# A change to a kernel

A Trainium2 kernel in Tile for eight cores. Each change is traced through the code before it is run; then its result is given, and at the end why.

## The inputs

From the reference program:

~~~python
kernel_name = 'mk_seq_preln_d1_jaxref_r4_f66671'
~~~

The reference program's inputs, by name, type and shape, before any split over the cores:

~~~text
L0_attn_x: bfloat16 [2, 2048, 256]
L0_attn_Wq: bfloat16 [256, 256]
L0_attn_bq: bfloat16 [256]
L0_attn_Wk: bfloat16 [256, 256]
L0_attn_bk: bfloat16 [256]
L0_attn_Wv: bfloat16 [256, 256]
L0_attn_bv: bfloat16 [256]
L0_attn_Wo: bfloat16 [256, 256]
L0_attn_bo: bfloat16 [256]
L0_ffn_w_gate: bfloat16 [704, 256]
L0_ffn_w_up: bfloat16 [704, 256]
L0_ffn_w_down: bfloat16 [256, 704]
~~~

## The kernel

This version passes the check below.

~~~python
import math
import numpy as np
import ml_dtypes
import concourse.bass as bass
import concourse.tile as tile
from concourse import mybir
from concourse.libnrt import get_dma_mask_from_physical, logical_to_physical_core_id
BF = mybir.dt.bfloat16
F32 = mybir.dt.float32
I32 = mybir.dt.int32
I16 = mybir.dt.int16
OP = mybir.AluOpType
AF = mybir.ActivationFunctionType
AX = mybir.AxisListType
POOL = mybir.EngineType.Pool
T = 2048
D = 256
NB = 4
GROUP8 = [list(range(8))]
def input_shard_spec():
    return {
        "L0_attn_x": ("core_a", None, None),
        "L0_attn_Wq": (("core_b", "hbm"), None),
        "L0_attn_Wk": (("core_b", "hbm"), None),
        "L0_attn_Wv": (("core_b", "hbm"), None),
        "L0_attn_bq": (("core_b", "hbm"),),
        "L0_attn_bk": (("core_b", "hbm"),),
        "L0_attn_bv": (("core_b", "hbm"),),
        "L0_ffn_w_gate": (("core_a", "core_b", "hbm"), None),
        "L0_ffn_w_up": (("core_a", "core_b", "hbm"), None),
        "L0_ffn_w_down": (("core_a", "core_b", "hbm"), None),
    }
def _consts():
    bf = ml_dtypes.bfloat16
    ident = np.eye(128, dtype=np.float32)
    perm = np.zeros((128, 128), np.float32)
    fold = np.zeros((128, 128), np.float32)
    for h in range(4):
        for r in range(16):
            perm[h * 16 + r, 32 * h + r] = 1.0
            if r < 8:
                perm[h * 16 + r + 8, 32 * h + 16 + r] = -1.0
            else:
                perm[h * 16 + r - 8, 32 * h + 16 + r] = 1.0
            fold[32 * h + r, 32 * h + r] = 1.0
            fold[32 * h + 16 + r, 32 * h + r] = 1.0
    hb = np.zeros((128, 4), np.float32)
    for i in range(64):
        hb[i, i // 16] = 1.0 / 16
    cb = np.concatenate([ident, perm, fold, hb], axis=1).astype(bf)
    pos = np.arange(1, T + 1, dtype=np.float64)
    theta = 2500.0 ** (-2.0 * np.arange(8) / 16)
    rope = np.zeros((128, T), np.float64)
    for h in range(4):
        for r in range(16):
            rope[32 * h + r] = np.cos(pos * theta[r % 8])
            rope[32 * h + 16 + r] = np.sin(pos * theta[r % 8])
    g = -4 * 0.55 * np.sqrt(2 * np.log(pos)) / 3
    cf = np.zeros((128, 20), np.float32)
    cf[:, :16] = g.reshape(16, 128).T
    cf[16::32, 16] = 1.0
    cf[:, 17] = -0.5
    return cb, rope.astype(bf), cf
def kernel(tc, ins, outs):
    nc = tc.nc
    out = outs[0]
    x = ins["L0_attn_x"]
    cb_np, rope_np, cf_np = _consts()
    cb_d = nc.inline_tensor(cb_np, name="cb")
    rope_d = nc.inline_tensor(rope_np, name="rope")
    cf_d = nc.inline_tensor(cf_np, name="cf")
    pid = nc.sync.partition_id()
    tok0 = (pid & 3) * 128
    with (
        tc.sbuf_pool(name="const", bufs=1) as cp,
        tc.sbuf_pool(name="work", bufs=2) as wp,
        tc.sbuf_pool(name="pp", bufs=4) as pp,
        tc.psum_pool(name="psS", bufs=2) as psS,
        tc.psum_pool(name="psO", bufs=1) as psO,
        tc.psum_pool(name="psM", bufs=2) as psM,
    ):
        cb = cp.tile([128, 388], BF, name="cb_s")
        rope = cp.tile([128, T], BF, name="rope_s")
        cf = cp.tile([128, 20], F32, name="cf_s")
        xt = [cp.tile([128, 4, D], BF, name=f"xt{j}") for j in range(NB)]
        xres = cp.tile([128, NB, D], BF, name="xres")
        wnat = cp.tile([64, 3, D], BF, name="wnat")
        brow = cp.tile([1, 128], BF, name="brow")
        bcol = cp.tile([64, 2], BF, name="bcol")
        bo_r = cp.tile([1, D], BF, name="bo_r")
        wo_n = cp.tile([128, 2, 256], BF, name="wo_n")
        wo_p = cp.tile([128, 2, 512], BF, name="wo_p")
        wt = cp.tile([128, 688], BF, name="wt")
        ones = cp.tile([128, 128], BF, name="ones")
        ct = cp.tile([128, 16, 128], BF, name="ct")
        vx = [cp.tile([128, 4, 4, 32], BF, name=f"vx{j}") for j in range(NB)]
        qT = [cp.tile([128, 512], BF, name=f"qT{j}") for j in range(NB)]
        kT = [cp.tile([128, 512], BF, name=f"kT{j}") for j in range(NB)]
        yall = [cp.tile([128, 4, 128], BF, name=f"yall{j}") for j in range(NB)]
        oall = [cp.tile([128, 8, D], BF, name=f"oall{j}") for j in range(NB)]
        wall = cp.tile([128, 8, 608], BF, name="wall")
        piece = cp.tile([128, 608], BF, name="piece")
        ident = cb[:, 0:128]
        perm = cb[0:64, 128:256]
        fold = cb[:, 256:384]
        hb = cb[0:64, 384:388]
        nhalf = cf[:, 17:18]
        def xblk(j):
            return x[0, j * 512 : (j + 1) * 512, :].rearrange("(t p) f -> p t f", p=128)
        nc.sync.dma_start(out=xt[0][:], in_=xblk(0))
        nc.scalar.dma_start(out=cb[:], in_=cb_d[:])
        for i, n in enumerate(("q", "k", "v")):
            nc.scalar.dma_start(out=wnat[:, i, :], in_=ins[f"L0_attn_W{n}"][:, :])
        nc.sync.dma_start(out=rope[:, 0:512], in_=rope_d[:, 0:512])
        nc.sync.dma_start(out=cf[:], in_=cf_d[:])
        for i, n in enumerate(("q", "k")):
            nc.scalar.dma_start(
                out=bcol[:, i : i + 1], in_=ins[f"L0_attn_b{n}"][:].rearrange("(p o) -> p o", o=1)
            )
        nc.sync.dma_start(out=brow[:, 0:64], in_=ins["L0_attn_bv"][:].rearrange("(o p) -> o p", o=1))
        nc.sync.dma_start(out=brow[:, 64:128], in_=ins["L0_attn_bq"][:].rearrange("(o p) -> o p", o=1))
        nc.sync.dma_start(out=xt[1][:], in_=xblk(1))
        nc.vector.memset(wt[64:128, 0:512], 0.0)
        nc.sync.dma_start(out=wt[0:88, 0:256], in_=ins["L0_ffn_w_gate"][:, :])
        nc.sync.dma_start(out=wt[0:88, 256:512], in_=ins["L0_ffn_w_up"][:, :])
        nc.sync.dma_start(
            out=wt[:, 512:688], in_=ins["L0_ffn_w_down"][:, :].rearrange("r (c k) -> (r c) k", c=4)
        )
        nc.sync.dma_start(out=rope[:, 512:T], in_=rope_d[:, 512:T])
        nc.sync.dma_start(out=xt[2][:], in_=xblk(2))
        nc.sync.dma_start(out=xt[3][:], in_=xblk(3))
        nc.sync.dma_start(
            out=wo_n[:], in_=ins["L0_attn_Wo"][:, :].rearrange("(a p) f -> p a f", p=128)
        )
        nc.sync.dma_start(out=bo_r[:], in_=ins["L0_attn_bo"][:].rearrange("(o p) -> o p", o=1))
        for j in range(NB):
            nc.sync.dma_start(out=xres[:, j, :], in_=x[0, bass.ds(tok0 + j * 512, 128), :])
        nc.vector.memset(ones[:], 1.0)
        nc.gpsimd.memset(ct[:], 0.0)
        for j in range(NB):
            nc.gpsimd.memset(vx[j][:], 0.0)
            nc.gpsimd.memset(oall[j][:], 0.0)
        nc.gpsimd.memset(wo_p[:], 0.0)
        with tc.collective(
            replica_groups=GROUP8,
            shared_outs=[wall[:], *[t[:] for t in yall], *[t[:] for t in oall]],
            sems=1 + 2 * NB,
        ) as cc:
            wsem, ysem, osem = cc.sems[0], cc.sems[1 : 1 + NB], cc.sems[1 + NB :]
            wqk = cp.tile([128, 2, 2, 128], BF, name="wqk")
            wvq = cp.tile([128, 2, 128], BF, name="wvq")
            p1 = psM.tile([128, 2, 2, 128], F32, name="m")
            for i in range(2):
                for kt in range(2):
                    nc.tensor.matmul(
                        p1[:, i, kt, :], lhsT=wnat[:, i, kt * 128 : kt * 128 + 128], rhs=perm,
                        start=True, stop=True,
                    )
            nc.scalar.copy(out=wqk[:], in_=p1[:])
            p2 = psM.tile([128, 2, 2, 64], F32, name="m")
            for kt in range(2):
                for w, i in ((0, 2), (1, 0)):
                    nc.tensor.matmul(
                        p2[:, kt, w, :], lhsT=wnat[:, i, kt * 128 : kt * 128 + 128],
                        rhs=ident[0:64, 0:64], start=True, stop=True,
                    )
            nc.scalar.copy(out=wvq[:].rearrange("p k (w o) -> p k w o", w=2), in_=p2[:])
            kl1 = wp.tile([64, 1], F32, name="kl1")
            nc.vector.tensor_reduce(
                out=kl1[:], in_=wnat[:, 1, :], axis=AX.X, op=OP.add, apply_absolute_value=True
            )
            kab = wp.tile([64, 1], F32, name="kab")
            nc.vector.tensor_reduce(
                out=kab[:], in_=bcol[:, 1:2], axis=AX.X, op=OP.max, apply_absolute_value=True
            )
            kv = wp.tile([64, 1], BF, name="kv")
            nc.vector.scalar_tensor_tensor(
                out=kv[:], in0=kl1[:], scalar=1.2533 / 16, in1=kab[:], op0=OP.mult, op1=OP.add
            )
            p3 = psM.tile([128, 8], F32, name="m")
            for i in range(2):
                nc.tensor.matmul(p3[:, i : i + 1], lhsT=perm, rhs=bcol[:, i : i + 1], start=True, stop=True)
            nc.tensor.matmul(
                p3[:, 4:8], lhsT=kv[:, 0:1].to_broadcast([64, 128]), rhs=hb, start=True, stop=True
            )
            bext = cp.tile([128, 8], F32, name="bext")
            nc.vector.tensor_copy(out=bext[:, 0:2], in_=p3[:, 0:2])
            nc.vector.tensor_copy(out=bext[:, 4:8], in_=p3[:, 4:8])
            gk = cp.tile([128, 16, 4], F32, name="gk")
            nc.vector.tensor_tensor(
                out=gk[:],
                in0=cf[:, 0:16].unsqueeze(2).to_broadcast([128, 16, 4]),
                in1=bext[:, 4:8].unsqueeze(1).to_broadcast([128, 16, 4]),
                op=OP.mult,
            )
            def layernorm(src, n, xh, tag):
                st = wp.tile([128, n, 6], F32, name=f"st{tag}")
                mv = wp.tile([128, n, 2], F32, name=f"mv{tag}")
                for t in range(n):
                    nc.vector.bn_stats(out=st[:, t, :], in_=src[:, t, :])
                    nc.vector.bn_aggr(out=mv[:, t, :], in_=st[:, t, :])
                ve = wp.tile([128, n], F32, name=f"ve{tag}")
                nc.gpsimd.tensor_scalar(
                    out=ve[:], in0=mv[:, :, 1], scalar1=1e-5, scalar2=1.0, op0=OP.add, op1=OP.mult
                )
                rs = wp.tile([128, n], F32, name=f"rs{tag}")
                nc.gpsimd.tensor_tensor(
                    out=rs[:], in0=ve[:], in1=nhalf.to_broadcast([128, n]), op=OP.pow
                )
                for t in range(n):
                    nc.vector.tensor_scalar(
                        out=xh[:, t, :], in0=src[:, t, :], scalar1=mv[:, t, 0:1], scalar2=rs[:, t : t + 1],
                        op0=OP.subtract, op1=OP.mult,
                    )
            def project(j):
                xh = wp.tile([128, 4, D], BF, name="xh")
                layernorm(xt[j], 4, xh, "a")
                xT = wp.tile([128, 2, 512], BF, name="xT")
                pt = psM.tile([128, 2, 512], BF, name="m")
                for t in range(4):
                    for kt in range(2):
                        nc.tensor.transpose(
                            pt[:, kt, t * 128 : t * 128 + 128], xh[:, t, kt * 128 : kt * 128 + 128], ident
                        )
                if j == 0:
                    nc.scalar.copy(out=xT[:], in_=pt[:])
                else:
                    nc.vector.tensor_copy(out=xT[:], in_=pt[:])
                pv = psM.tile([128, 4, 128], F32, name="m")
                for t in range(4):
                    for kt in range(2):
                        nc.tensor.matmul(
                            pv[:, t, :], lhsT=xT[:, kt, t * 128 : t * 128 + 128], rhs=wvq[:, kt, :],
                            start=(kt == 0), stop=False,
                        )
                    nc.tensor.matmul(pv[:, t, :], lhsT=ones[0:1, :], rhs=brow[:], start=False, stop=True)
                nc.vector.tensor_copy(
                    out=vx[j][:, :, :, 0:16], in_=pv[:, :, 0:64].rearrange("p t (h d) -> p t h d", h=4)
                )
                qm = wp.tile([128, 4, 4], F32, name="qm")
                nc.vector.tensor_reduce(
                    out=qm[:], in_=pv[:, :, 64:128].rearrange("p t (h d) -> p t h d", h=4),
                    axis=AX.X, op=OP.max, apply_absolute_value=True,
                )
                nc.vector.tensor_tensor(
                    out=ct[:, 4 * j : 4 * j + 4, 16::32], in0=qm[:], in1=gk[:, 4 * j : 4 * j + 4, :], op=OP.mult
                )
                for i, dst in ((1, kT[j]), (0, qT[j])):
                    pq = psM.tile([128, 512], F32, name="m")
                    for kt in range(2):
                        nc.tensor.matmul(
                            pq[:], lhsT=wqk[:, i, kt, :], rhs=xT[:, kt, :], start=(kt == 0), stop=(kt == 1)
                        )
                    tr = wp.tile([128, 512], BF, name=f"tr{i}")
                    nc.vector.scalar_tensor_tensor(
                        out=tr[:], in0=pq[:], scalar=bext[:, i : i + 1], in1=rope[:, j * 512 : j * 512 + 512],
                        op0=OP.add, op1=OP.mult,
                    )
                    pf = psM.tile([128, 512], F32, name="m")
                    nc.tensor.matmul(pf[:], lhsT=fold, rhs=tr[:], start=True, stop=(i == 1))
                    if i == 0:
                        for t in range(4):
                            nc.tensor.matmul(
                                pf[:, t * 128 : t * 128 + 128], lhsT=ct[:, 4 * j + t, :], rhs=ident,
                                start=False, stop=(t == 3),
                            )
                        if j == 0:
                            nc.scalar.copy(out=dst[:], in_=pf[:])
                        else:
                            nc.vector.tensor_copy(out=dst[:], in_=pf[:])
                    else:
                        nc.vector.tensor_scalar(
                            out=dst[:], in0=pf[:], scalar1=cf[:, 16:17], scalar2=1.0, op0=OP.add, op1=OP.mult
                        )
            def attention(j):
                o = psO.tile([128, 512], F32, name="o")
                l = psO.tile([128, 512], F32, name="l")
                steps = [(kt, p) for kt in range(4 * j + 4) for p in range(2)]
                last = 4 * j + 3
                pend = []
                def scores(kt, p):
                    q0 = max(0, (kt - 4 * j) * 128)
                    s = psS.tile([128, 2, 512], F32, name="s")
                    for hh in range(2):
                        r = 32 * (2 * p + hh)
                        nc.tensor.matmul(
                            s[:, hh, q0:512],
                            lhsT=kT[kt // 4][r : r + 32, (kt % 4) * 128 : (kt % 4) * 128 + 128],
                            rhs=qT[j][r : r + 32, q0:512], start=True, stop=True, tile_position=(r, 0),
                        )
                    pr = pp.tile([128, 2, 512], BF, name="p")
                    nc.scalar.activation(out=pr[:, :, q0:512], in_=s[:, :, q0:512], func=AF.Exp, scale=0.25)
                    if kt >= 4 * j:
                        nc.gpsimd.affine_select(
                            out=pr[:, :, q0 : q0 + 128], in_=pr[:, :, q0 : q0 + 128],
                            pattern=[[0, 2], [1, 128]], compare_op=OP.is_ge, fill=0.0, base=0,
                            channel_multiplier=-1,
                        )
                    return kt, p, q0, pr
                def av(kt, p, q0, pr):
                    for dst, what in ((o, 0), (l, 1)):
                        for hh in range(2):
                            h = 2 * p + hh
                            r = 32 * h
                            lhsT = vx[kt // 4][:, kt % 4, h, :] if what == 0 else ones[:, 0:32]
                            nc.tensor.matmul(
                                dst[r : r + 32, q0:512], lhsT=lhsT, rhs=pr[:, hh, q0:512],
                                start=(kt == 0), stop=(kt == last), tile_position=(0, r),
                                skip_group_check=True,
                            )
                for st in steps:
                    pend.append(scores(*st))
                    if len(pend) > 2:
                        av(*pend.pop(0))
                for e in pend:
                    av(*e)
                rl = wp.tile([128, 512], F32, name="rl")
                nc.vector.reciprocal(out=rl[:], in_=l[:])
                yT = wp.tile([128, 512], BF, name="yT")
                nc.vector.tensor_tensor(out=yT[:], in0=o[:], in1=rl[:], op=OP.mult)
                return yT
            def targets(arm, ranks):
                res = []
                for r in ranks:
                    phys = logical_to_physical_core_id(arm.logical - arm.logical % 8 + r, arm.node_id_4)
                    res.append((phys % 8, get_dma_mask_from_physical(int(arm) % 128, phys)))
                return res
            def send_y(j, yT):
                for arm in tc.SwitchCoreId([POOL], n=128):
                    me = arm.logical % 8
                    b, g = me // 4, me % 4
                    tr = []
                    for s, (pnc, _) in enumerate(targets(arm, [4 * b + s for s in range(4)])):
                        tr.append(
                            bass.RemoteDMATransfer(
                                dma_engine_mask=0xF << (4 * ((s - g) % 4)),
                                src=yT[:, s * 128 : s * 128 + 128],
                                dst=bass.Dst(
                                    yall[j][:, g, :], rid=arm.pa.rid, pnc=pnc, write_sem=ysem[j].sem
                                ),
                            )
                        )
                    cc.remote_dma_fused(tr)
                cc.wait_inc(ysem[j], 16, acquire=[yall[j][:]])
            def send_o(j, ot):
                for arm in tc.SwitchCoreId([POOL], n=128):
                    me = arm.logical % 8
                    ((pnc, mask),) = targets(arm, [0])
                    cc.remote_dma(
                        oall[j][:, me, :], ot[:], remote_sem=osem[j], pid=pnc, routing_id=arm.pa.rid,
                        dma_engine_mask=mask,
                    )
                    if me == 0:
                        total = 0
                        for r in range(8):
                            pr = logical_to_physical_core_id(arm.logical + r, arm.node_id_4)
                            total += bin(get_dma_mask_from_physical(pr, int(arm) % 128)).count("1")
                        cc.wait_inc(osem[j], total, acquire=[oall[j][:]])
                for b in range(2):
                    eng = nc.sync
                    eng.dma_start(
                        out=out[b, j * 512 : j * 512 + 512, :].rearrange("(g p) f -> p g f", g=4),
                        in_=oall[j][:, 4 * b : 4 * b + 4, :],
                    )
            def quant_exact(src, nb, dst):
                v = src.rearrange("p (n e) -> p n e", e=16)
                am = wp.tile([128, nb], F32, name="wam")
                nc.vector.tensor_reduce(out=am[:], in_=v, axis=AX.X, op=OP.max, apply_absolute_value=True)
                sc = wp.tile([128, nb], F32, name="wsc")
                nc.vector.tensor_scalar(
                    out=sc[:], in0=am[:], scalar1=1.0 / 6, scalar2=1e-12, op0=OP.mult, op1=OP.max
                )
                inv = wp.tile([128, nb], F32, name="winv")
                nc.vector.reciprocal(out=inv[:], in_=sc[:])
                nc.vector.tensor_scalar(
                    out=inv[:], in0=inv[:], scalar1=1.0 - 2.0**-22, scalar2=None, op0=OP.mult
                )
                xn = wp.tile([128, nb, 16], F32, name="wxn")
                nc.vector.tensor_tensor(
                    out=xn[:], in0=v, in1=inv[:].unsqueeze(2).to_broadcast([128, nb, 16]), op=OP.mult
                )
                ex = wp.tile([128, nb, 16], F32, name="wex")
                nc.vector.tensor_single_scalar(
                    out=ex[:].bitcast(I32), in_=xn[:].bitcast(I32), scalar=0x7F800000, op=OP.bitwise_and
                )
                nc.vector.tensor_scalar(
                    out=ex[:], in0=ex[:], scalar1=1.0, scalar2=1.5 * 2.0**22, op0=OP.max, op1=OP.mult
                )
                nc.vector.tensor_tensor(out=xn[:], in0=xn[:], in1=ex[:], op=OP.add)
                nc.vector.tensor_tensor(out=xn[:], in0=xn[:], in1=ex[:], op=OP.subtract)
                nc.vector.tensor_tensor(
                    out=dst.rearrange("p (n e) -> p n e", e=16), in0=xn[:],
                    in1=sc[:].unsqueeze(2).to_broadcast([128, nb, 16]), op=OP.mult,
                )
            def quant(src, nb, dst, tag):
                v = src.rearrange("p (n e) -> p n e", e=16)
                am = wp.tile([128, nb], F32, name=f"am{tag}")
                nc.vector.tensor_reduce(out=am[:], in_=v, axis=AX.X, op=OP.max, apply_absolute_value=True)
                sc = wp.tile([128, nb], F32, name=f"sc{tag}")
                nc.vector.tensor_scalar(
                    out=sc[:], in0=am[:], scalar1=1.0 / 6, scalar2=1e-12, op0=OP.mult, op1=OP.max
                )
                inv = wp.tile([128, nb], F32, name=f"inv{tag}")
                nc.vector.reciprocal(out=inv[:], in_=sc[:])
                xn = wp.tile([128, nb, 16], BF, name=f"xn{tag}")
                nc.vector.tensor_tensor(
                    out=xn[:], in0=v, in1=inv[:].unsqueeze(2).to_broadcast([128, nb, 16]), op=OP.mult
                )
                ex = wp.tile([128, nb, 16], BF, name=f"ex{tag}")
                nc.vector.tensor_single_scalar(
                    out=ex[:].bitcast(I16), in_=xn[:].bitcast(I16), scalar=0x7F80, op=OP.bitwise_and
                )
                nc.vector.tensor_scalar(
                    out=ex[:], in0=ex[:], scalar1=1.0, scalar2=96.0, op0=OP.max, op1=OP.mult
                )
                nc.vector.tensor_tensor(out=xn[:], in0=xn[:], in1=ex[:], op=OP.add)
                nc.vector.tensor_tensor(out=xn[:], in0=xn[:], in1=ex[:], op=OP.subtract)
                nc.vector.tensor_tensor(
                    out=dst.rearrange("p (n e) -> p n e", e=16), in0=xn[:],
                    in1=sc[:].unsqueeze(2).to_broadcast([128, nb, 16]), op=OP.mult,
                )
            def ffn_weights():
                wq = cp.tile([128, 688], BF, name="wq")
                quant_exact(wt[:], 43, wq[:])
                pt = psM.tile([128, 4, 128], BF, name="m")
                for i in range(4):
                    nc.tensor.transpose(pt[:, i, 0:88], wq[0:88, i * 128 : i * 128 + 128], ident[0:88, 0:88])
                nc.vector.tensor_copy(
                    out=piece[:, 0:352].rearrange("p (i o) -> p i o", i=4), in_=pt[:, :, 0:88]
                )
                pd = psM.tile([128, 2, 128], BF, name="m")
                for hf in range(2):
                    nc.tensor.transpose(pd[0:88, hf, :], wq[:, 512 + hf * 88 : 600 + hf * 88], ident)
                nc.gpsimd.memset(piece[64:128, 352:608], 0.0)
                for hf in range(2):
                    nc.vector.tensor_copy(
                        out=piece[0:88, 352 + hf * 128 : 480 + hf * 128].rearrange("p (c r) -> p c r", c=4),
                        in_=pd[0:88, hf, :].rearrange("p (r c) -> p c r", c=4),
                    )
                inc = cc.remote_dma_broadcast_einops(
                    wall[:], piece[:], remote_sem=wsem, repeat="R p f -> S p R f"
                )
                cc.wait_inc(wsem, inc, acquire=[wall[:]])
            woT = cp.tile([128, 4, D], BF, name="woT")
            def wo_prep():
                nc.gpsimd.tensor_copy(
                    out=wo_p[:].rearrange("p a (s d) -> p a s d", d=32)[:, :, :, 0:16],
                    in_=wo_n[:].rearrange("p a (s d) -> p a s d", d=16),
                )
                for s in range(4):
                    po = psM.tile([128, 2, 128], F32, name="m")
                    for a in range(2):
                        nc.tensor.matmul(
                            po[:, a, :], lhsT=wo_p[:, a, s * 128 : s * 128 + 128], rhs=ident, start=True, stop=True
                        )
                    nc.vector.tensor_copy(out=woT[:, s, :].rearrange("p (a o) -> p a o", a=2), in_=po[:])
            def ffn(j):
                po = psM.tile([128, D], F32, name="m")
                for s in range(4):
                    nc.tensor.matmul(po[:], lhsT=yall[j][:, s, :], rhs=woT[:, s, :], start=(s == 0), stop=False)
                nc.tensor.matmul(po[:], lhsT=ones[0:1, :], rhs=bo_r[:], start=False, stop=True)
                x1 = wp.tile([128, 1, D], F32, name="x1")
                nc.vector.tensor_tensor(out=x1[:, 0, :], in0=po[:], in1=xres[:, j, :], op=OP.add)
                x2 = wp.tile([128, 1, D], BF, name="x2")
                layernorm(x1, 1, x2, "b")
                x2q = wp.tile([128, D], BF, name="x2q")
                quant(x2[:, 0, :], 16, x2q[:], "x")
                pt = psM.tile([128, 2, 128], BF, name="m")
                for kt in range(2):
                    nc.tensor.transpose(pt[:, kt, :], x2q[:, kt * 128 : kt * 128 + 128], ident)
                x2T = wp.tile([128, 2, 128], BF, name="x2T")
                nc.vector.tensor_copy(out=x2T[:], in_=pt[:])
                h = wp.tile([128, 704], BF, name="h")
                for hf in range(2):
                    gu = []
                    for w in range(2):
                        pg = psM.tile([128, 4, 88], F32, name="m")
                        for kt in range(2):
                            o0 = w * 176 + kt * 88
                            nc.tensor.matmul(
                                pg[:], lhsT=x2T[:, kt, :], rhs=wall[:, 4 * hf : 4 * hf + 4, o0 : o0 + 88],
                                start=(kt == 0), stop=(kt == 1),
                            )
                        gu.append(pg[:].rearrange("p r i -> p (r i)"))
                    th = wp.tile([128, 352], F32, name="th")
                    nc.scalar.activation(out=th[:], in_=gu[0], func=AF.Tanh, scale=0.5)
                    u1 = wp.tile([128, 352], F32, name="u1")
                    nc.vector.scalar_tensor_tensor(
                        out=u1[:], in0=th[:], scalar=1.0, in1=gu[1], op0=OP.add, op1=OP.mult
                    )
                    nc.vector.scalar_tensor_tensor(
                        out=h[:, hf * 352 : hf * 352 + 352], in0=u1[:], scalar=0.5, in1=gu[0],
                        op0=OP.mult, op1=OP.mult,
                    )
                hq = wp.tile([128, 704], BF, name="hq")
                quant(h[:], 44, hq[:], "h")
                ph = psM.tile([128, 8, 128], BF, name="m")
                for r in range(8):
                    nc.tensor.transpose(ph[0:88, r, :], hq[:, r * 88 : r * 88 + 88], ident)
                hT = wp.tile([88, 8, 128], BF, name="hT")
                nc.vector.tensor_copy(out=hT[:], in_=ph[0:88, :, :])
                pd = psM.tile([128, 8, 32], F32, name="m")
                for t in range(8):
                    c, hf = t // 2, t % 2
                    o0 = 352 + hf * 128 + c * 32
                    nc.tensor.matmul(
                        pd[:], lhsT=hT[:, t, :], rhs=wall[0:88, :, o0 : o0 + 32], start=(t == 0), stop=(t == 7)
                    )
                ot = wp.tile([128, D], BF, name="ot")
                nc.vector.tensor_tensor(
                    out=ot[:], in0=x1[:, 0, :], in1=pd[:].rearrange("p r o -> p (r o)"), op=OP.add
                )
                send_o(j, ot)
            project(0)
            project(1)
            ffn_weights()
            wo_prep()
            for j in range(NB):
                yT = attention(j)
                send_y(j, yT)
                if j + 2 < NB:
                    project(j + 2)
                ffn(j)
~~~

## The check

Each version is built for the chip and then run in the instruction-level simulator with its race detector on. The run must end, and the outputs must be finite and agree with the reference within bounds. A version can fail by a data race, a semaphore race, a deadlock, NaN or inf, wrong values, a read of memory that it has not written, or a refusal by the build. The simulator fills memory that was never written with NaN and refuses most reads of bytes that still belong to an earlier tile. Tile gives a tile its slot at its first write; tiles of one tag take their slots in the order in which the code first writes them, while other ready work may be reordered; a deadlock over slots is found when the kernel is built.

## Change 1, to the kernel above

~~~diff
--- before.py
+++ after.py
@@ -16,6 +16,7 @@
 T = 2048
 D = 256
 NB = 4
+LAG = 3
 GROUP8 = [list(range(8))]
 def input_shard_spec():
     return {
@@ -47,7 +48,12 @@
     hb = np.zeros((128, 4), np.float32)
     for i in range(64):
         hb[i, i // 16] = 1.0 / 16
-    cb = np.concatenate([ident, perm, fold, hb], axis=1).astype(bf)
+    e0 = np.zeros((128, 128), np.float32)
+    e0[0] = 1.0
+    kk, qq = np.meshgrid(np.arange(128), np.arange(128), indexing="ij")
+    neg = np.where(kk > qq, -1e6, 0.0)
+    zer = np.zeros((128, 128), np.float32)
+    cb = np.concatenate([ident, perm, fold, e0, neg, zer, hb], axis=1).astype(bf)
     pos = np.arange(1, T + 1, dtype=np.float64)
     theta = 2500.0 ** (-2.0 * np.arange(8) / 16)
     rope = np.zeros((128, T), np.float64)
@@ -74,36 +80,38 @@
     with (
         tc.sbuf_pool(name="const", bufs=1) as cp,
         tc.sbuf_pool(name="work", bufs=2) as wp,
-        tc.sbuf_pool(name="pp", bufs=4) as pp,
+        tc.sbuf_pool(name="pp", bufs=6) as pp,
         tc.psum_pool(name="psS", bufs=2) as psS,
         tc.psum_pool(name="psO", bufs=1) as psO,
-        tc.psum_pool(name="psM", bufs=2) as psM,
+        tc.psum_pool(name="psM", bufs=3) as psM,
     ):
-        cb = cp.tile([128, 388], BF, name="cb_s")
+        cb = cp.tile([128, 772], BF, name="cb_s")
         rope = cp.tile([128, T], BF, name="rope_s")
         cf = cp.tile([128, 20], F32, name="cf_s")
         xt = [cp.tile([128, 4, D], BF, name=f"xt{j}") for j in range(NB)]
         xres = cp.tile([128, NB, D], BF, name="xres")
         wnat = cp.tile([64, 3, D], BF, name="wnat")
-        brow = cp.tile([1, 128], BF, name="brow")
+        brow = cp.tile([128, 128], BF, name="brow")
         bcol = cp.tile([64, 2], BF, name="bcol")
-        bo_r = cp.tile([1, D], BF, name="bo_r")
+        bo_r = cp.tile([128, D], BF, name="bo_r")
+        xrb = cp.tile([128, NB, D], F32, name="xrb")
         wo_n = cp.tile([128, 2, 256], BF, name="wo_n")
-        wo_p = cp.tile([128, 2, 512], BF, name="wo_p")
         wt = cp.tile([128, 688], BF, name="wt")
-        ones = cp.tile([128, 128], BF, name="ones")
         ct = cp.tile([128, 16, 128], BF, name="ct")
-        vx = [cp.tile([128, 4, 4, 32], BF, name=f"vx{j}") for j in range(NB)]
+        vx = [cp.tile([128, 4, 4, 17], BF, name=f"vx{j}") for j in range(NB)]
         qT = [cp.tile([128, 512], BF, name=f"qT{j}") for j in range(NB)]
         kT = [cp.tile([128, 512], BF, name=f"kT{j}") for j in range(NB)]
-        yall = [cp.tile([128, 4, 128], BF, name=f"yall{j}") for j in range(NB)]
+        yall = [cp.tile([128, D], BF, name=f"yall{j}") for j in range(NB)]
         oall = [cp.tile([128, 8, D], BF, name=f"oall{j}") for j in range(NB)]
         wall = cp.tile([128, 8, 608], BF, name="wall")
         piece = cp.tile([128, 608], BF, name="piece")
         ident = cb[:, 0:128]
         perm = cb[0:64, 128:256]
         fold = cb[:, 256:384]
-        hb = cb[0:64, 384:388]
+        e0 = cb[:, 384:512]
+        neg = cb[:, 512:640]
+        zer = cb[:, 640:768]
+        hb = cb[0:64, 768:772]
         nhalf = cf[:, 17:18]
         def xblk(j):
             return x[0, j * 512 : (j + 1) * 512, :].rearrange("(t p) f -> p t f", p=128)
@@ -117,10 +125,11 @@
             nc.scalar.dma_start(
                 out=bcol[:, i : i + 1], in_=ins[f"L0_attn_b{n}"][:].rearrange("(p o) -> p o", o=1)
             )
-        nc.sync.dma_start(out=brow[:, 0:64], in_=ins["L0_attn_bv"][:].rearrange("(o p) -> o p", o=1))
-        nc.sync.dma_start(out=brow[:, 64:128], in_=ins["L0_attn_bq"][:].rearrange("(o p) -> o p", o=1))
+        nc.sync.dma_start(out=brow[0:1, 0:64], in_=ins["L0_attn_bv"][:].rearrange("(o p) -> o p", o=1))
+        nc.sync.dma_start(out=brow[0:1, 64:128], in_=ins["L0_attn_bq"][:].rearrange("(o p) -> o p", o=1))
         nc.sync.dma_start(out=xt[1][:], in_=xblk(1))
         nc.vector.memset(wt[64:128, 0:512], 0.0)
+        nc.vector.memset(brow[:], 0.0)
         nc.sync.dma_start(out=wt[0:88, 0:256], in_=ins["L0_ffn_w_gate"][:, :])
         nc.sync.dma_start(out=wt[0:88, 256:512], in_=ins["L0_ffn_w_up"][:, :])
         nc.sync.dma_start(
@@ -132,15 +141,18 @@
         nc.sync.dma_start(
             out=wo_n[:], in_=ins["L0_attn_Wo"][:, :].rearrange("(a p) f -> p a f", p=128)
         )
-        nc.sync.dma_start(out=bo_r[:], in_=ins["L0_attn_bo"][:].rearrange("(o p) -> o p", o=1))
+        nc.sync.dma_start(
+            out=bo_r[:], in_=ins["L0_attn_bo"][:].rearrange("(o p) -> o p", o=1).to_broadcast([128, D])
+        )
         for j in range(NB):
             nc.sync.dma_start(out=xres[:, j, :], in_=x[0, bass.ds(tok0 + j * 512, 128), :])
-        nc.vector.memset(ones[:], 1.0)
-        nc.gpsimd.memset(ct[:], 0.0)
+        nc.gpsimd.memset(ct[:, 0:4, :], 0.0)
         for j in range(NB):
-            nc.gpsimd.memset(vx[j][:], 0.0)
-            nc.gpsimd.memset(oall[j][:], 0.0)
-        nc.gpsimd.memset(wo_p[:], 0.0)
+            nc.gpsimd.memset(vx[j][:], 1.0)
+        nc.gpsimd.memset(ct[:, 4:16, :], 0.0)
+        nc.gpsimd.tensor_tensor(
+            out=xrb[:], in0=xres[:], in1=bo_r[:].unsqueeze(1).to_broadcast([128, NB, D]), op=OP.add
+        )
         with tc.collective(
             replica_groups=GROUP8,
             shared_outs=[wall[:], *[t[:] for t in yall], *[t[:] for t in oall]],
@@ -233,7 +245,7 @@
                             pv[:, t, :], lhsT=xT[:, kt, t * 128 : t * 128 + 128], rhs=wvq[:, kt, :],
                             start=(kt == 0), stop=False,
                         )
-                    nc.tensor.matmul(pv[:, t, :], lhsT=ones[0:1, :], rhs=brow[:], start=False, stop=True)
+                    nc.tensor.matmul(pv[:, t, :], lhsT=e0, rhs=brow[:], start=False, stop=True)
                 nc.vector.tensor_copy(
                     out=vx[j][:, :, :, 0:16], in_=pv[:, :, 0:64].rearrange("p t (h d) -> p t h d", h=4)
                 )
@@ -272,60 +284,69 @@
                         nc.vector.tensor_scalar(
                             out=dst[:], in0=pf[:], scalar1=cf[:, 16:17], scalar2=1.0, op0=OP.add, op1=OP.mult
                         )
+            obank = {}
+            ybuf = {}
+            pend = []
+            def scores(j, kt, p):
+                q0 = max(0, (kt - 4 * j) * 128)
+                s = psS.tile([128, 2, 512], F32, name="s")
+                for hh in range(2):
+                    r = 32 * (2 * p + hh)
+                    nc.tensor.matmul(
+                        s[:, hh, q0:512],
+                        lhsT=kT[kt // 4][r : r + 32, (kt % 4) * 128 : (kt % 4) * 128 + 128],
+                        rhs=qT[j][r : r + 32, q0:512], start=True, stop=(kt < 4 * j), tile_position=(r, 0),
+                        skip_group_check=True,
+                    )
+                if kt >= 4 * j:
+                    for hh in range(2):
+                        nc.tensor.matmul(
+                            s[:, hh, q0 : q0 + 128], lhsT=ident, rhs=neg, start=False, stop=True,
+                            skip_group_check=True,
+                        )
+                pr = pp.tile([128, 2, 512], BF, name="p")
+                nc.scalar.activation(out=pr[:, :, q0:512], in_=s[:, :, q0:512], func=AF.Exp, scale=0.25)
+                pend.append((j, kt, p, pr))
+                if len(pend) > LAG:
+                    av()
+            def av():
+                j, kt, p, pr = pend.pop(0)
+                if kt == 0 and p == 0:
+                    obank[j] = psO.tile([128, 4, 4, 17], F32, name="o")
+                    nc.tensor.matmul(
+                        obank[j][:].rearrange("p a h d -> p (a h d)"), lhsT=zer, rhs=cb[:, 0:272],
+                        start=True, stop=False, skip_group_check=True,
+                    )
+                o = obank[j]
+                for hh in range(2):
+                    h = 2 * p + hh
+                    for qt in range(max(0, kt - 4 * j), 4):
+                        nc.tensor.matmul(
+                            o[:, qt, h, :], lhsT=pr[:, hh, qt * 128 : qt * 128 + 128],
+                            rhs=vx[kt // 4][:, kt % 4, h, :], start=False, stop=(kt == 4 * j + qt),
+                            skip_group_check=True,
+                        )
+                if kt == 4 * j + 3 and p == 1:
+                    of = o[:].rearrange("p a h d -> p (a h) d")
+                    rl = wp.tile([128, 16], F32, name="rl")
+                    nc.vector.reciprocal(out=rl[:], in_=of[:, :, 16])
+                    y = wp.tile([128, 4, 64], BF, name="y")
+                    nc.vector.tensor_tensor(
+                        out=y[:].rearrange("p a (h d) -> p (a h) d", d=16), in0=of[:, :, 0:16],
+                        in1=rl[:].unsqueeze(2).to_broadcast([128, 16, 16]), op=OP.mult,
+                    )
+                    send_y(j, y)
             def attention(j):
-                o = psO.tile([128, 512], F32, name="o")
-                l = psO.tile([128, 512], F32, name="l")
-                steps = [(kt, p) for kt in range(4 * j + 4) for p in range(2)]
-                last = 4 * j + 3
-                pend = []
-                def scores(kt, p):
-                    q0 = max(0, (kt - 4 * j) * 128)
-                    s = psS.tile([128, 2, 512], F32, name="s")
-                    for hh in range(2):
-                        r = 32 * (2 * p + hh)
-                        nc.tensor.matmul(
-                            s[:, hh, q0:512],
-                            lhsT=kT[kt // 4][r : r + 32, (kt % 4) * 128 : (kt % 4) * 128 + 128],
-                            rhs=qT[j][r : r + 32, q0:512], start=True, stop=True, tile_position=(r, 0),
-                        )
-                    pr = pp.tile([128, 2, 512], BF, name="p")
-                    nc.scalar.activation(out=pr[:, :, q0:512], in_=s[:, :, q0:512], func=AF.Exp, scale=0.25)
-                    if kt >= 4 * j:
-                        nc.gpsimd.affine_select(
-                            out=pr[:, :, q0 : q0 + 128], in_=pr[:, :, q0 : q0 + 128],
-                            pattern=[[0, 2], [1, 128]], compare_op=OP.is_ge, fill=0.0, base=0,
-                            channel_multiplier=-1,
-                        )
-                    return kt, p, q0, pr
-                def av(kt, p, q0, pr):
-                    for dst, what in ((o, 0), (l, 1)):
-                        for hh in range(2):
-                            h = 2 * p + hh
-                            r = 32 * h
-                            lhsT = vx[kt // 4][:, kt % 4, h, :] if what == 0 else ones[:, 0:32]
-                            nc.tensor.matmul(
-                                dst[r : r + 32, q0:512], lhsT=lhsT, rhs=pr[:, hh, q0:512],
-                                start=(kt == 0), stop=(kt == last), tile_position=(0, r),
-                                skip_group_check=True,
-                            )
-                for st in steps:
-                    pend.append(scores(*st))
-                    if len(pend) > 2:
-                        av(*pend.pop(0))
-                for e in pend:
-                    av(*e)
-                rl = wp.tile([128, 512], F32, name="rl")
-                nc.vector.reciprocal(out=rl[:], in_=l[:])
-                yT = wp.tile([128, 512], BF, name="yT")
-                nc.vector.tensor_tensor(out=yT[:], in0=o[:], in1=rl[:], op=OP.mult)
-                return yT
+                for kt in range(4 * j + 4):
+                    for p in range(2):
+                        scores(j, kt, p)
             def targets(arm, ranks):
                 res = []
                 for r in ranks:
                     phys = logical_to_physical_core_id(arm.logical - arm.logical % 8 + r, arm.node_id_4)
                     res.append((phys % 8, get_dma_mask_from_physical(int(arm) % 128, phys)))
                 return res
-            def send_y(j, yT):
+            def send_y(j, y):
                 for arm in tc.SwitchCoreId([POOL], n=128):
                     me = arm.logical % 8
                     b, g = me // 4, me % 4
@@ -334,15 +355,16 @@
                         tr.append(
                             bass.RemoteDMATransfer(
                                 dma_engine_mask=0xF << (4 * ((s - g) % 4)),
-                                src=yT[:, s * 128 : s * 128 + 128],
+                                src=y[:, s, :],
                                 dst=bass.Dst(
-                                    yall[j][:, g, :], rid=arm.pa.rid, pnc=pnc, write_sem=ysem[j].sem
+                                    yall[j][:, g * 64 : g * 64 + 64], rid=arm.pa.rid, pnc=pnc, write_sem=ysem[j].sem
                                 ),
                             )
                         )
                     cc.remote_dma_fused(tr)
                 cc.wait_inc(ysem[j], 16, acquire=[yall[j][:]])
-            def send_o(j, ot):
+            def send_o(j):
+                ot = olist[j]
                 for arm in tc.SwitchCoreId([POOL], n=128):
                     me = arm.logical % 8
                     ((pnc, mask),) = targets(arm, [0])
@@ -396,12 +418,13 @@
                 v = src.rearrange("p (n e) -> p n e", e=16)
                 am = wp.tile([128, nb], F32, name=f"am{tag}")
                 nc.vector.tensor_reduce(out=am[:], in_=v, axis=AX.X, op=OP.max, apply_absolute_value=True)
-                sc = wp.tile([128, nb], F32, name=f"sc{tag}")
+                sc = wp.tile([128, nb], BF, name=f"sc{tag}")
                 nc.vector.tensor_scalar(
                     out=sc[:], in0=am[:], scalar1=1.0 / 6, scalar2=1e-12, op0=OP.mult, op1=OP.max
                 )
-                inv = wp.tile([128, nb], F32, name=f"inv{tag}")
-                nc.vector.reciprocal(out=inv[:], in_=sc[:])
+                inv = wp.tile([128, nb], BF, name=f"inv{tag}")
+                with nc.allow_low_precision(reason="the block scale multiplies bf16 data"):
+                    nc.vector.reciprocal(out=inv[:], in_=sc[:])
                 xn = wp.tile([128, nb, 16], BF, name=f"xn{tag}")
                 nc.vector.tensor_tensor(
                     out=xn[:], in0=v, in1=inv[:].unsqueeze(2).to_broadcast([128, nb, 16]), op=OP.mult
@@ -441,26 +464,24 @@
                     wall[:], piece[:], remote_sem=wsem, repeat="R p f -> S p R f"
                 )
                 cc.wait_inc(wsem, inc, acquire=[wall[:]])
-            woT = cp.tile([128, 4, D], BF, name="woT")
+            woT = cp.tile([128, 2, D], BF, name="woT")
             def wo_prep():
-                nc.gpsimd.tensor_copy(
-                    out=wo_p[:].rearrange("p a (s d) -> p a s d", d=32)[:, :, :, 0:16],
-                    in_=wo_n[:].rearrange("p a (s d) -> p a s d", d=16),
-                )
-                for s in range(4):
-                    po = psM.tile([128, 2, 128], F32, name="m")
+                po = psM.tile([128, 2, 2, 128], BF, name="m")
+                for kt in range(2):
                     for a in range(2):
-                        nc.tensor.matmul(
-                            po[:, a, :], lhsT=wo_p[:, a, s * 128 : s * 128 + 128], rhs=ident, start=True, stop=True
-                        )
-                    nc.vector.tensor_copy(out=woT[:, s, :].rearrange("p (a o) -> p a o", a=2), in_=po[:])
+                        nc.tensor.transpose(po[:, kt, a, :], wo_n[:, a, kt * 128 : kt * 128 + 128], ident)
+                nc.vector.tensor_copy(out=woT[:].rearrange("p k (a o) -> p k a o", a=2), in_=po[:])
             def ffn(j):
+                py = psM.tile([128, 2, 128], BF, name="m")
+                for kt in range(2):
+                    nc.tensor.transpose(py[:, kt, :], yall[j][:, kt * 128 : kt * 128 + 128], ident)
+                yT = wp.tile([128, 2, 128], BF, name="yT")
+                nc.vector.tensor_copy(out=yT[:], in_=py[:])
                 po = psM.tile([128, D], F32, name="m")
-                for s in range(4):
-                    nc.tensor.matmul(po[:], lhsT=yall[j][:, s, :], rhs=woT[:, s, :], start=(s == 0), stop=False)
-                nc.tensor.matmul(po[:], lhsT=ones[0:1, :], rhs=bo_r[:], start=False, stop=True)
+                for kt in range(2):
+                    nc.tensor.matmul(po[:], lhsT=yT[:, kt, :], rhs=woT[:, kt, :], start=(kt == 0), stop=(kt == 1))
                 x1 = wp.tile([128, 1, D], F32, name="x1")
-                nc.vector.tensor_tensor(out=x1[:, 0, :], in0=po[:], in1=xres[:, j, :], op=OP.add)
+                nc.vector.tensor_tensor(out=x1[:, 0, :], in0=po[:], in1=xrb[:, j, :], op=OP.add)
                 x2 = wp.tile([128, 1, D], BF, name="x2")
                 layernorm(x1, 1, x2, "b")
                 x2q = wp.tile([128, D], BF, name="x2q")
@@ -506,18 +527,29 @@
                     nc.tensor.matmul(
                         pd[:], lhsT=hT[:, t, :], rhs=wall[0:88, :, o0 : o0 + 32], start=(t == 0), stop=(t == 7)
                     )
-                ot = wp.tile([128, D], BF, name="ot")
+                ot = wp.tile([128, D], BF, name=f"ot{j}")
                 nc.vector.tensor_tensor(
                     out=ot[:], in0=x1[:, 0, :], in1=pd[:].rearrange("p r o -> p (r o)"), op=OP.add
                 )
-                send_o(j, ot)
+                olist[j] = ot
+            olist = {}
             project(0)
+            attention(0)
             project(1)
             ffn_weights()
             wo_prep()
-            for j in range(NB):
-                yT = attention(j)
-                send_y(j, yT)
-                if j + 2 < NB:
-                    project(j + 2)
-                ffn(j)
+            attention(1)
+            project(2)
+            ffn(0)
+            attention(2)
+            project(3)
+            ffn(1)
+            send_o(0)
+            attention(3)
+            ffn(2)
+            while pend:
+                av()
+            send_o(1)
+            send_o(2)
+            ffn(3)
+            send_o(3)
~~~

### Trace

1. Inventory, in diff order.
- `LAG = 3`; `cb` grows to 772 columns with `e0`, `neg`, `zer`, and `hb` moves to 768:772.
- `pp` goes from 4 to 6 slots and `psM` from 2 to 3.
- `brow` and `bo_r` become 128 partitions; `xrb` is new; `wo_p` and `ones` go; `vx` is 17 wide; `yall` is `[128, D]`.
- The `brow` DMAs now target row 0, and a `brow` memset is added after them. `bo_r` gets a broadcast load.
- `ct` memset is split, `vx` is filled with 1.0, and the `oall` and `wo_p` memsets are removed. `xrb` is added on GpSimd.
- The bias matmul uses `e0`. Attention is rewritten: a mask by matmul, a new `av`, and one `o` bank.
- `send_y` slices change; `send_o` takes `olist[j]`.
- `quant` scales become bf16; `wo_prep` uses transposes; `ffn` transposes `yall`; the call order changes.

2. PSUM space. `s` is 2·512·4 = 4096 B, two banks, times 2 slots = 4. `o` is 4·4·17·4 = 1088 B, one bank. `psM` takes 3 slots of at most 2048 B (`pt` of `project`: 2·512·2 = 2048). The sum is 4+1+3 = 8 banks, exactly the 8 that exist.

3. Constants. Widths 128·6+4 = 772 match the tile. `e0` is 384:512, `neg` 512:640, `zer` 640:768. `e0` has ones in row 0 only, so `lhsT=e0, rhs=brow[:]` gives `brow[0, n]` on every token, provided rows 1–127 are finite.

4. Who writes `brow` last? The code order is `dma_start(out=brow[0:1, 0:64]...)`, `dma_start(out=brow[0:1, 64:128]...)`, `xt[1]`, `memset(wt...)`, then `memset(brow[:], 0.0)`. The write-after-write dependency is kept in trace order, so the memset waits for both DMAs and zeroes row 0. No later line reloads it. `bv` is therefore dropped from V, and `bq` from the `qm` bound. There is no race. The `bq` loss only shifts the softmax stabiliser; queries still get `bext` through `bcol`. The `bv` loss changes the values unless `bv` is zero or small against the bounds; the drawing of inputs is not printed, so its size cannot be fixed.

5. Scores. For j=0, kt=0, p=0: rows r=0 and 32 write banks hh=0 and 1 with start set; then `lhsT=ident, rhs=neg` adds -1e6 where key > query, on columns 0:128. The bits there are set by the start matmul, so it adds. exp(0.25·(-1e6)) is 0. At kt=3, q0=384 and columns 384:512 are covered. For j=1, kt=3 no mask is added; kt=4 is the first diagonal tile.

6. Could the 32-row tile and the 128-row matmul collide in one bank? The Trainium skill's PSUM page reports collisions between different row tiles of one tiling mode. Here the second matmul spans the full array, row group r included, and matmuls start and complete in program order. That page does not say how a mode switch behaves, so a small doubt stays open.

7. `av`. At kt=0, p=0 the `zer` matmul writes 272 columns of zeros with start set, so every later start=False adds. 4·4·17 = 272 agrees. For kt=4j+2 the qt loop is 2,3, reading `pr` columns 256:512, which the activation wrote from q0=256. `vx` column 16 stays 1.0 since `project` writes only 0:16, so column 16 of `o` is the denominator. The divide reads one PSUM operand and one SBUF operand, which is legal.

8. Slots of `o` and `p`. With LAG 3 at most four `pr` are live against six slots. The last `av` of block 0 runs at the third `scores` call of attention(1); it emits the reads of `o` and `send_y(0)` before `obank[1]` is first written. The one-slot tag turns over in code order, so it cannot cycle.

9. Availability. `send_y(0)` precedes `ffn(0)`, `send_y(1)` is inside attention(2) before `ffn(1)`, `send_y(2)` inside attention(3) before `ffn(2)`, and `while pend: av()` sends block 3 before `ffn(3)`. Four transfers with four engines each keep the 16 of `wait_inc`. On every core the sends come before the waits in the same order. `olist` is set before each `send_o`, and `ot{j}` has its own tag.

10. Output projection. `y[:, s, :]` is 64 columns and lands at `g*64`; feature g·64+16h+d is the column order of Wo. Transposing `wo_n[:, a, kt*128...]` gives feature by output, matching `woT[:, kt, a*128+o]`. `bo` enters once, through `xrb`, whose inputs are in SBUF. The bf16 block scales carry rounding near 2^-9, modest beside the four-bit grid.

11. Removed block: `nc.gpsimd.memset(oall[j][:], 0.0)`. Who writes `oall[j]` now? Only `cc.remote_dma(oall[j][:, me, :], ...)`, with `targets(arm, [0])`, so only core 0's copy is written. The wait and acquire are under `if me == 0`. The store follows the switch: `eng.dma_start(out=out[b, ...], in_=oall[j][:, 4 * b : 4 * b + 4, :])`, with no core condition. Cores 1 to 7 therefore run it.

12. Is any other writer present on cores 1–7? Searching `oall`: the allocation, `shared_outs`, the remote write to rank 0, the acquire, the store. `shared_outs` only names the buffer. `wall` and `yall` differ: they receive data on all eight cores. So on seven cores the store reads 128×8×256 elements that nothing wrote. The simulator holds NaN there, and the store reads them. Whether those cores' outputs are collected is not printed; the read itself stands on every schedule.

13. Weighing. Slots, banks, masks and semaphore counts hold. Two faults remain: the unwritten `oall` read on cores 1–7, certain and first met at `send_o(0)`, and the zeroed `bv`, which would show only when values are compared and depends on the inputs. The forecast is a failure by reading never-written memory, with wrong values from `brow` as the runner-up.

Verdict before the run: it reads memory that it has not written, or goes out of bounds (chance of passing: 30 in 100).

### Result

The version read memory that it had not written, or went out of bounds.

~~~text
concourse.bass_interp.WorkerFailure: Worker process crashed during simulation: 2 (exit code 1), 3 (exit code 1), 4 (exit code 1), 5 (exit code 1), 6 (exit code 1), 7 (exit code 1), 8 (exit code 1)
Worker 2 raised RuntimeError: Attempt to read data for sbuf tensor oall0_146 (id: 38) accessed memory that's uninitialized
(The other workers' errors are in this exception's `raised`, and on stderr.)
~~~

## Trying a fix

Steps 11 and 12 found this: `oall0_146` is `oall[0]`, and workers 2 to 8 are the seven cores that no `send_o` targets. Restoring its memset before the collective supplies the bytes. The `brow` memset of step 4 also moves ahead of its loads, so `bv` and `bq` survive.

~~~diff
--- before.py
+++ after.py
@@ -126,9 +126,9 @@
                 out=bcol[:, i : i + 1], in_=ins[f"L0_attn_b{n}"][:].rearrange("(p o) -> p o", o=1)
             )
+        nc.vector.memset(brow[:], 0.0)
         nc.sync.dma_start(out=brow[0:1, 0:64], in_=ins["L0_attn_bv"][:].rearrange("(o p) -> o p", o=1))
         nc.sync.dma_start(out=brow[0:1, 64:128], in_=ins["L0_attn_bq"][:].rearrange("(o p) -> o p", o=1))
         nc.sync.dma_start(out=xt[1][:], in_=xblk(1))
         nc.vector.memset(wt[64:128, 0:512], 0.0)
-        nc.vector.memset(brow[:], 0.0)
         nc.sync.dma_start(out=wt[0:88, 0:256], in_=ins["L0_ffn_w_gate"][:, :])
         nc.sync.dma_start(out=wt[0:88, 256:512], in_=ins["L0_ffn_w_up"][:, :])
@@ -150,4 +150,5 @@
         for j in range(NB):
             nc.gpsimd.memset(vx[j][:], 1.0)
+            nc.gpsimd.memset(oall[j][:], 0.0)
         nc.gpsimd.memset(ct[:, 4:16, :], 0.0)
         nc.gpsimd.tensor_tensor(
~~~

All four `oall` tiles are filled before the collective opens, as in the passing version, so every core stores written bytes. `brow` keeps zeros in rows 1 to 127 and the biases in row 0. No space total or semaphore count changes. The remaining risks are the bf16 block scales, whose rounding can move a value across a four-bit tie, and the mask matmul over 32-row tiles; both look smaller than the chance of a pass. Chance of passing: 80 in 100.

The patched version passed the check.

The run confirms that the restored `oall` memsets close the read on every core; it was not run on a chip. The patch cures the fault by taking back one line of the change, the removal of those memsets, so seven cores again store zeros. Letting only core 0 run the store would be another place to mend. The switch around `if me == 0` names only `POOL` while the store is issued from `nc.sync`, and `out` would stay unwritten on the other seven cores. The moved `brow` memset was not tested alone, so its need is not proven by this run.

## Why change 1 failed

The deciding rule, that a store may not read bytes of its core's SBUF that neither that core nor a peer has written, comes from the check and applies to each core separately: a remote write covers only the core that receives. Before the change the same store ran on every core, but the memset had filled the buffer with zeros.

On a chip the seven cores would store leftover SBUF bytes to their `out`. Whether those outputs count, or share memory with rank 0's, is not printed, so harm is unclear.

The trace in hindsight. The forecast was right. Steps 11 and 12 decided it, and step 13's "first met at `send_o(0)`" agrees with the buffer that the message names.

Steps 2, 8 and 9 hold when recounted, and the patched version passed with those banks, slots and semaphore counts unchanged.

Step 4's erased `brow` is real in the code, but its effect on the outputs was never compared: the first run ended before any values were, and the patched version already has the memset ahead of the loads. Step 6's doubt over mixed tile sizes is settled for the simulator only, since the patched version keeps those matmuls. Step 12 rightly left output collection open.

To carry over. When a change deletes a memset of a buffer that remote writes fill, list for every core which writer remains, local or remote, and check that on each core that reads the buffer one of them has written every byte before the read.
